# Second run of warm-up matmuls ahead of the expert phase, gated by a marker from the GpSimd queue

A Trainium2 kernel in raw Bass, reviewed for correctness before it was run.

## The reference

~~~python
import numpy as np
import jax
import jax.numpy as jnp
def _softmax(x, axis=-1):
    return jax.nn.softmax(x, axis=axis)
def _gelu(x):
    return jax.nn.gelu(x, approximate=True)
def _silu(x):
    return jax.nn.silu(x)
def _sigmoid(x):
    return jax.nn.sigmoid(x)
def _layernorm(x, axis=-1, eps=1e-05):
    m = jnp.mean(x, axis=axis, keepdims=True)
    v = jnp.var(x, axis=axis, keepdims=True)
    return (x - m) / jnp.sqrt(v + eps)
def _scatter_add(tgt, idx, src, axis=0):
    return tgt.at[idx].add(src)
def _segment_sum(src, seg, n):
    return jax.ops.segment_sum(src, seg, n)
kernel_name = 'mk_xattn_ffn_d1_seqx_r8_3459d7'
def setup_inputs(seed: int=0):
    np.random.seed(seed)
    _w = jnp.asarray
    def _rec_inputs():
        import jax
        import jax.numpy as jnp
        _rk = jax.random.key(seed)
        x = -0.0002928 + 1 * jax.random.normal(jax.random.fold_in(_rk, 1), (4, 256, 256), jnp.float32)
        _lenS = 256 - jax.random.randint(jax.random.fold_in(_rk, 7), (4,), 0, max(1, 256 // 4) + 1, jnp.int32)
        _lenS2 = 64 - jax.random.randint(jax.random.fold_in(_rk, 8), (4,), 0, max(1, 64 // 4) + 1, jnp.int32)
        _ctx_512P = jax.random.normal(jax.random.fold_in(_rk, 11), (4, 16, 64), jnp.float32)
        _ctx_512c = jax.random.dirichlet(jax.random.fold_in(_rk, 511), 0.3 * jnp.ones((16,), jnp.float32), (4, 64))
        _ctx_512t = jnp.einsum('bsk,bkd->bsd', _ctx_512c, _ctx_512P)
        _ctx_512t = _ctx_512t * jax.lax.rsqrt(jnp.mean(jnp.square(_ctx_512t)) + 1e-12) * 0.953939
        ctx_512 = 0.000227908 + 0.99994 * (_ctx_512t + 0.3 * jax.random.normal(jax.random.fold_in(_rk, 611), (4, 64, 64), jnp.float32))
        return (x, ctx_512)
    x, ctx_512 = _rec_inputs()
    def _L0_xattn_setup():
        import jax, jax.numpy as jnp
        import numpy as np
        B, S, L = (2, 128, 128)
        DIM_Q, H, K, D_C, D_CQ, R = (256, 16, 128, 64, 192, 64)
        def _rope_tables(seq_len, dim, dtype):
            inv_freq = 1.0 / 10000.0 ** (jnp.arange(0, dim, 2, dtype=dtype) / dim)
            t = jnp.arange(seq_len, dtype=dtype)
            freqs = t[:, None] * inv_freq[None, :]
            sin = jnp.repeat(jnp.sin(freqs), 2, axis=-1)
            cos = jnp.repeat(jnp.cos(freqs), 2, axis=-1)
            return (sin, cos)
        def _rotate_half(x):
            h = x.shape[-1] // 2
            return jnp.concatenate([-x[..., h:], x[..., :h]], axis=-1)
        key = jax.random.key(seed)
        ks = jax.random.split(key, 8)
        s_in = 1.0 / np.sqrt(DIM_Q)
        s_k = 1.0 / np.sqrt(K)
        s_cq = 1.0 / np.sqrt(D_CQ)
        s_c = 1.0 / np.sqrt(D_C)
        return {'hidden_q': jax.random.normal(ks[0], (B, S, DIM_Q), jnp.float32), 'kv_c': jax.random.normal(ks[1], (B, L, D_C), jnp.float32), 'Wq': jax.random.normal(ks[2], (H * K, DIM_Q), jnp.float32) * s_in, 'w_kc_q': jax.random.normal(ks[3], (H, K, D_CQ), jnp.float32) * s_k, 'w_kc_kv': jax.random.normal(ks[4], (H, K, D_C), jnp.float32) * s_k, 'W_qr': jax.random.normal(ks[5], (H, D_CQ, R), jnp.float32) * s_cq / np.sqrt(R), 'W_kr': jax.random.normal(ks[6], (H, D_C, R), jnp.float32) * s_c, 'Wo': jax.random.normal(ks[7], (DIM_Q, H * K), jnp.float32) * s_k}
    _L0_xattn_all = _L0_xattn_setup()
    _L0_xattn_in = {k: v for k, v in _L0_xattn_all.items() if k in ('Wq', 'w_kc_q', 'w_kc_kv', 'W_qr', 'W_kr', 'Wo')}
    del _L0_xattn_all
    def _L0_ffn_setup():
        import jax, jax.numpy as jnp
        import numpy as np
        from jax import lax
        E = 64
        H = 256
        I = 88
        G = 8
        TOPK_GROUP = 4
        K = 8
        B, S = (2, 256)
        N = B * S
        CAP = 2 * N * K // E
        SCALE = 2.5
        def _route(x, router_weight, e_bias):
            logits = x.astype(jnp.float32) @ router_weight.astype(jnp.float32).T
            scores = jax.nn.sigmoid(logits)
            sc = scores + e_bias
            n = x.shape[0]
            group_scores = lax.top_k(sc.reshape(n, G, E // G), 2)[0].sum(-1)
            grp_idx = lax.top_k(group_scores, TOPK_GROUP)[1]
            group_mask = jnp.zeros((n, G), jnp.float32).at[jnp.arange(n)[:, None], grp_idx].set(1.0)
            score_mask = jnp.repeat(group_mask, E // G, axis=1)
            masked = jnp.where(score_mask > 0, sc, 0.0)
            topk_idx = lax.top_k(masked, K)[1]
            topk_w = jnp.take_along_axis(scores, topk_idx, axis=1)
            topk_w = topk_w / (topk_w.sum(-1, keepdims=True) + 1e-20)
            return (topk_idx, topk_w * SCALE)
        def _moe_experts(x, topk_idx, topk_w, w_gate, w_up, w_down):
            n = x.shape[0]
            flat_e = topk_idx.reshape(-1)
            rows = jnp.repeat(jnp.arange(n), K)
            oh = jax.nn.one_hot(flat_e, E, dtype=jnp.int32)
            pos = jnp.cumsum(oh, axis=0) - oh
            pos = jnp.take_along_axis(pos, flat_e[:, None], axis=1)[:, 0]
            valid = (pos < CAP).astype(x.dtype)
            p = jnp.minimum(pos, CAP - 1)
            buf = jnp.zeros((E, CAP, H), x.dtype).at[flat_e, p].add(x[rows] * valid[:, None])
            g = jnp.einsum('ech,ehi->eci', buf, w_gate)
            u = jnp.einsum('ech,ehi->eci', buf, w_up)
            y = jnp.einsum('eci,eih->ech', jax.nn.silu(g) * u, w_down)
            y_tok = y[flat_e, p] * (topk_w.reshape(-1) * valid)[:, None]
            return jnp.zeros((n, H), x.dtype).at[rows].add(y_tok)
        def _shared_mlp(x, sh_gate, sh_up, sh_down):
            return jax.nn.silu(x @ sh_gate) * (x @ sh_up) @ sh_down
        key = jax.random.key(seed)
        ks = jax.random.split(key, 9)
        f32 = jnp.float32
        return {'hidden_states': jax.random.normal(ks[0], (B, S, H), f32), 'router_weight': jax.random.normal(ks[1], (E, H), f32) * (2.0 / H) ** 0.5, 'e_bias': jnp.zeros((E,), f32), 'w_gate': jax.random.normal(ks[2], (E, H, I), f32) * (1.0 / H) ** 0.5, 'w_up': jax.random.normal(ks[3], (E, H, I), f32) * (1.0 / H) ** 0.5, 'w_down': jax.random.normal(ks[4], (E, I, H), f32) * (1.0 / I) ** 0.5, 'sh_gate': jax.random.normal(ks[5], (H, I), f32) * (1.0 / H) ** 0.5, 'sh_up': jax.random.normal(ks[6], (H, I), f32) * (1.0 / H) ** 0.5, 'sh_down': jax.random.normal(ks[7], (I, H), f32) * (1.0 / I) ** 0.5}
    _L0_ffn_all = _L0_ffn_setup()
    _L0_ffn_in = {k: v for k, v in _L0_ffn_all.items() if k in ('router_weight', 'e_bias', 'w_gate', 'w_up', 'w_down', 'sh_gate', 'sh_up', 'sh_down')}
    del _L0_ffn_all
    return {'x': x, 'ctx_512': ctx_512, 'L0_xattn_Wq': _L0_xattn_in['Wq'], 'L0_xattn_w_kc_q': _L0_xattn_in['w_kc_q'], 'L0_xattn_w_kc_kv': _L0_xattn_in['w_kc_kv'], 'L0_xattn_W_qr': _L0_xattn_in['W_qr'], 'L0_xattn_W_kr': _L0_xattn_in['W_kr'], 'L0_xattn_Wo': _L0_xattn_in['Wo'], 'L0_ffn_router_weight': _L0_ffn_in['router_weight'], 'L0_ffn_e_bias': _L0_ffn_in['e_bias'], 'L0_ffn_w_gate': _L0_ffn_in['w_gate'], 'L0_ffn_w_up': _L0_ffn_in['w_up'], 'L0_ffn_w_down': _L0_ffn_in['w_down'], 'L0_ffn_sh_gate': _L0_ffn_in['sh_gate'], 'L0_ffn_sh_up': _L0_ffn_in['sh_up'], 'L0_ffn_sh_down': _L0_ffn_in['sh_down']}
def reference(x, ctx_512, L0_xattn_Wq, L0_xattn_w_kc_q, L0_xattn_w_kc_kv, L0_xattn_W_qr, L0_xattn_W_kr, L0_xattn_Wo, L0_ffn_router_weight, L0_ffn_e_bias, L0_ffn_w_gate, L0_ffn_w_up, L0_ffn_w_down, L0_ffn_sh_gate, L0_ffn_sh_up, L0_ffn_sh_down):
    import jax
    import jax.numpy as jnp
    def _L0_xattn_ref(hidden_q, kv_c, Wq, w_kc_q, w_kc_kv, W_qr, W_kr, Wo):
        import jax, jax.numpy as jnp
        import numpy as np
        B, S, L = (2, 128, 128)
        DIM_Q, H, K, D_C, D_CQ, R = (256, 16, 128, 64, 192, 64)
        def _rope_tables(seq_len, dim, dtype):
            inv_freq = 1.0 / 10000.0 ** (jnp.arange(0, dim, 2, dtype=dtype) / dim)
            t = jnp.arange(seq_len, dtype=dtype)
            freqs = t[:, None] * inv_freq[None, :]
            sin = jnp.repeat(jnp.sin(freqs), 2, axis=-1)
            cos = jnp.repeat(jnp.cos(freqs), 2, axis=-1)
            return (sin, cos)
        def _rotate_half(x):
            h = x.shape[-1] // 2
            return jnp.concatenate([-x[..., h:], x[..., :h]], axis=-1)
        b, s, _ = hidden_q.shape
        l = kv_c.shape[1]
        q_hk = (hidden_q @ Wq.T).reshape(b, s, H, K)
        q_big = jnp.einsum('bshk,hkq->bshq', q_hk, w_kc_q)
        sin, cos = _rope_tables(l, D_C, kv_c.dtype)
        kv_rope = kv_c * cos[None] + _rotate_half(kv_c) * sin[None]
        q_r = jnp.einsum('bshq,hqr->bhsr', q_big, W_qr)
        k_r = jnp.einsum('bld,hdr->bhlr', kv_rope, W_kr)
        scores = jnp.einsum('bhsr,bhlr->bhsl', q_r, k_r)
        attn = jax.nn.softmax(scores, axis=-1)
        ctx_c = jnp.einsum('bhsl,bld->bhsd', attn, kv_rope)
        ctx_lat = jnp.einsum('bhsd,hkd->bshk', ctx_c, w_kc_kv)
        out = ctx_lat.reshape(b, s, H * K) @ Wo.T
        return out
    def _L0_ffn_ref(hidden_states, router_weight, e_bias, w_gate, w_up, w_down, sh_gate, sh_up, sh_down):
        import jax, jax.numpy as jnp
        import numpy as np
        from jax import lax
        E = 64
        H = 256
        I = 88
        G = 8
        TOPK_GROUP = 4
        K = 8
        B, S = (2, 256)
        N = B * S
        CAP = 2 * N * K // E
        SCALE = 2.5
        def _route(x, router_weight, e_bias):
            logits = x.astype(jnp.float32) @ router_weight.astype(jnp.float32).T
            scores = jax.nn.sigmoid(logits)
            sc = scores + e_bias
            n = x.shape[0]
            group_scores = lax.top_k(sc.reshape(n, G, E // G), 2)[0].sum(-1)
            grp_idx = lax.top_k(group_scores, TOPK_GROUP)[1]
            group_mask = jnp.zeros((n, G), jnp.float32).at[jnp.arange(n)[:, None], grp_idx].set(1.0)
            score_mask = jnp.repeat(group_mask, E // G, axis=1)
            masked = jnp.where(score_mask > 0, sc, 0.0)
            topk_idx = lax.top_k(masked, K)[1]
            topk_w = jnp.take_along_axis(scores, topk_idx, axis=1)
            topk_w = topk_w / (topk_w.sum(-1, keepdims=True) + 1e-20)
            return (topk_idx, topk_w * SCALE)
        def _moe_experts(x, topk_idx, topk_w, w_gate, w_up, w_down):
            n = x.shape[0]
            flat_e = topk_idx.reshape(-1)
            rows = jnp.repeat(jnp.arange(n), K)
            oh = jax.nn.one_hot(flat_e, E, dtype=jnp.int32)
            pos = jnp.cumsum(oh, axis=0) - oh
            pos = jnp.take_along_axis(pos, flat_e[:, None], axis=1)[:, 0]
            valid = (pos < CAP).astype(x.dtype)
            p = jnp.minimum(pos, CAP - 1)
            buf = jnp.zeros((E, CAP, H), x.dtype).at[flat_e, p].add(x[rows] * valid[:, None])
            g = jnp.einsum('ech,ehi->eci', buf, w_gate)
            u = jnp.einsum('ech,ehi->eci', buf, w_up)
            y = jnp.einsum('eci,eih->ech', jax.nn.silu(g) * u, w_down)
            y_tok = y[flat_e, p] * (topk_w.reshape(-1) * valid)[:, None]
            return jnp.zeros((n, H), x.dtype).at[rows].add(y_tok)
        def _shared_mlp(x, sh_gate, sh_up, sh_down):
            return jax.nn.silu(x @ sh_gate) * (x @ sh_up) @ sh_down
        orig_shape = hidden_states.shape
        x = hidden_states.reshape(-1, H)
        topk_idx, topk_w = _route(x, router_weight, e_bias)
        moe_out = _moe_experts(x, topk_idx, topk_w.astype(x.dtype), w_gate, w_up, w_down)
        out = moe_out + _shared_mlp(x, sh_gate, sh_up, sh_down)
        return out.reshape(orig_shape)
    x = x + _L0_xattn_ref(_layernorm(x, axis=-1), ctx_512, L0_xattn_Wq, L0_xattn_w_kc_q, L0_xattn_w_kc_kv, L0_xattn_W_qr, L0_xattn_W_kr, L0_xattn_Wo)
    x = x + _L0_ffn_ref(_layernorm(x, axis=-1), L0_ffn_router_weight, L0_ffn_e_bias, L0_ffn_w_gate, L0_ffn_w_up, L0_ffn_w_down, L0_ffn_sh_gate, L0_ffn_sh_up, L0_ffn_sh_down)
    return x
_drawn_inputs = setup_inputs
def setup_inputs(seed=0):
    import zlib
    import numpy as np
    out = dict(_drawn_inputs(seed))
    spreads = {'L0_ffn_e_bias': (0.0, 0.1)}
    factors = {}
    for name, (base, spread) in spreads.items():
        noise = np.random.default_rng([zlib.crc32(name.encode()), seed]).standard_normal(out[name].shape)
        drawn = base * np.exp(spread * noise) if base else spread * noise
        out[name] = jnp.asarray(drawn.astype(out[name].dtype))
    for name, factor in factors.items():
        out[name] = (out[name] * factor).astype(out[name].dtype)
    return out
~~~

## The kernel before

This version passed the check below.

Parts that the change does not touch are left out, as marked.

~~~python
import concourse.bass as bass
from concourse import mybir
from contextlib import ExitStack
P = 128
BATCH, SEQ, DIM = 4, 256, 256
TOK = BATCH * SEQ
TILES = TOK // P
TPB = SEQ // P
KEYS, DC = 64, 64
HEADS, HK, DQ, RK = 16, 128, 192, 64
PAIRS = HEADS // 2
QC = 2
QP = DQ // QC
CH = DIM // P
EXP, GRP, EPG = 64, 8, 8
TOPG, TOPK, FF = 4, 8, 88
CAP = 128
SCALE = 2.5
EPS = 1e-5
OUTS = 4
WARM = 3
NSUM = 4
TABLE = [m % 4 if m < 48 else m % 3 if m < 60 else m % 2 for m in range(EXP)]
CLOSING = (3, 2, 0, 1)
BIG = 3.0e38
PICKED = 2048.0
FAR = CAP - PICKED
NOROW = 2.0 * EXP * CAP
ROW = DIM + EXP + 4
C_NUM = DIM + EXP
C_IDENT = 0
C_KEY = C_IDENT + P
C_TOK = C_KEY + EXP
C_COS = C_TOK + TILES
C_SIN = C_COS + DC
C_TRI = C_SIN + DC
C_ALL = C_TRI + P
def program(nc, a, out, dbg):
    f32, f16, u32 = mybir.dt.float32, mybir.dt.float16, mybir.dt.uint32
    ALU, ACT, AX = mybir.AluOpType, mybir.ActivationFunctionType, mybir.AxisListType
    ctx = ExitStack()
    with ctx:
        def sb(name, shape, dt=f32):
            return ctx.enter_context(nc.sbuf_tensor(name, shape, dt))
        def sem(name):
            return ctx.enter_context(nc.semaphore(name))
        xe_table = nc.dram_tensor("xe_table", (EXP * CAP, ROW), f32, kind="Internal").ap()
        sums = [nc.dram_tensor(f"sums{s}", (TOK + CAP, DIM), f32, kind="Internal").ap() for s in range(NSUM)]
        const = sb("const", [P, C_ALL])
        x = sb("x", [P, TILES, DIM])
        hn = sb("hn", [P, TILES, ROW])
        hnT = sb("hnT", [P, CH, TOK])
        bd = sb("bd", [P, BATCH, 2, KEYS])
        g_sb = sb("g_sb", [P, CH, BATCH, PAIRS, P])
        v_sb = sb("v_sb", [P, BATCH, PAIRS, DIM])
        region = sb("region", [P, 26624])
        small = sb("small", [P, 2048])
        near16 = sb("near16", [P, P], f16)
        ones16 = sb("ones16", [P, P], f16)
        def view(base, off, *dims):
            n = 1
            for d in dims:
                n *= d
            ap = base[:, off:off + n]
            if len(dims) == 2:
                ap = ap.rearrange("p (a b) -> p a b", b=dims[1])
            if len(dims) == 3:
                ap = ap.rearrange("p (a b c) -> p a b c", b=dims[1], c=dims[2])
            if len(dims) == 4:
                ap = ap.rearrange("p (a b c d) -> p a b c d", b=dims[1], c=dims[2], d=dims[3])
            return ap
        wkcq = view(region, 0, HEADS, QC, HK)
        wqr = view(region, 4096, HEADS, QC, RK)
        wkr = view(region, 6144, PAIRS, 2, DC)
# ... lines 75 to 77 left out
        wq = view(region, 12288, HEADS, DIM)
        wo = view(region, 16384, HEADS, DIM)
        c_sb = view(region, 20480, PAIRS, DIM)
        f_sb = view(region, 22528, PAIRS, DIM)
        ctx_sb = view(region, 24576, 2, DC)
        kvr = view(region, 24704, 2, 2 * DC)
        kvt = view(region, 24960, 2, DC)
        p_sb = view(region, 4864, 2, HEADS * KEYS)
        pt_sb = view(region, 6912, 2, PAIRS, P)
        WG = EPG * CH * 2 * FF
        WD = EPG * DIM
        WSLOTS = 4
        w_at = [12288, 12288 + WG + WD, 0, WG + WD]
        wgu_sb = [view(region, o, EPG, CH, 2 * FF) for o in w_at]
        wdn_sb = [view(region, o + WG, EPG, DIM) for o in w_at]
        h_sh = view(region, 22016, TOK)
        empty = view(region, 26240 - ROW, ROW)
        zeros = view(region, 26240, DIM)
        g_flat = g_sb[:, :, :, :, :].rearrange("p a b c d -> p (a b c d)")
        v_flat = v_sb[:, :, :, :].rearrange("p a b c -> p (a b c)")
        XS = 3
        xe = [view(g_flat, s * GRP * ROW, GRP, ROW) for s in range(XS)]
        xt = [view(v_flat, s * 512, 2, CH, CAP) for s in range(2)]
        sg = [view(v_flat, 1024 + s * 256, 2, FF) for s in range(2)]
        hw = [view(v_flat, 1536 + s * 256, 2, FF) for s in range(2)]
        ht = [view(v_flat, 2048 + s * 256, 2, CAP) for s in range(2)]
        YS = 4
        ysb = [view(v_flat, 2560 + s * 512, 2, DIM) for s in range(YS)]
        sg_sh = view(v_flat, 4608, 512)
        SLOT = GRP * ROW
        acc = [view(g_flat, 2 * SLOT, TILES, DIM), view(g_flat, SLOT, TILES, DIM), view(g_flat, 0, TILES, DIM),
               view(v_flat, 5120, TILES, DIM)]
        at = [0]
        def take(*dims):
            n = 1
            for d in dims:
                n *= d
            v = view(small, at[0], *dims)
            at[0] += n
            return v
        rmax, rsum = take(2, HEADS), take(2, HEADS)
        stats, mv = take(TILES, 6), take(TILES, 2)
        veps, lnv, rs0, rs1, rstd = take(TILES), take(TILES), take(TILES), take(TILES), take(TILES)
        ebias = take(EXP)
        el, sc = take(EXP), take(EXP)
        s0 = take(EXP + 1)
        pair = take(GRP, EPG * (EPG - 1) // 2)
        gsum = take(2 * GRP)
        top4 = take(2 * 8)
        msk = take(EXP)
        rep = take(EXP + 1)
        top8, key8 = take(8), take(TOPK)
        wsum = take(TILES)
        key, keys = take(EXP), take(EXP)
        shw = view(region, 25536, 2 * CH, FF)
        shd = view(region, 24064, DIM)
        rw = view(region, 25216, CH, EXP)
        pick16 = region[:, 24320:24576].bitcast(f16).rearrange("p (t e) -> p t e", e=EXP)
        assert at[0] <= 2048
        rows8 = sb("rows8", [P, TILES * TOPK], u32)
        ident = const[:, C_IDENT:C_IDENT + P]
        bank = [ctx.enter_context(nc.psum_tensor(f"bank{i}", [P, 512], f32)) for i in range(8)]
        names = ("ld_const ld_x ld_ctx ld_wqr0 ld_wqr1 ld_wkr ld_wkcq0 ld_wkcq1 ld_wq0 ld_wq1 ld_wkv ld_wo ld_router ld_sh ld_empty "
                 "wkr_zero filled zeroed ctx_roped bd_zero zero_ok num_ok prep_mm prep_act prep_dve stats1 rstd1 hn1 "
                 "scores nmax expd probs pt pt_sb attn x_ok stats2 rstd2 hn2 "
                 "hn2T hn2T_sb logits elog pick slot_read rows weights spread "
                 "sh_gu sh_act sh_h sh_dn sh_added "
                 "tx xt_ok gu silu h th ht_ok dn y_ok "
                 "added outd d_chain a_chain small_ok").split()
        S = {n: sem(n) for n in names}
        s_w = [sem(f"ld_expert{s}") for s in range(WSLOTS)]
        s_xe = [[sem(f"ld_rows{s}_{pr}") for pr in range(4)] for s in range(XS)]
        s_sum = [sem(f"summed{s}") for s in range(NSUM)]
        s_acc = [[sem(f"ld_sums{s}_{q}") for q in range(OUTS)] for s in range(NSUM)]
        def sums_after(m, s):
            return 16 * TABLE[:max(m, 0)].count(s)
        block = ctx.enter_context(nc.Block())
        TPV = 2 * PAIRS
        items = ([("A", n) for n in range(2)] + [("K", 0)] + [("E", n) for n in range(2)]
                 + [("C", n) for n in range(4)] + [("G", n) for n in range(12)]
                 + [("H", n) for n in range(4)] + [("G", n) for n in range(12, 16)]
                 + [("F", n) for n in range(4)] + [("V", n) for n in range(TPV)])
        NI = len(items)
        NV = NI - 4 - TPV
        bank_of = [n % 8 if n < NV else 4 + (n - NV) % 4 for n in range(NI)]
        by_act = [n < 13 or n % 2 == 0 for n, it in enumerate(items[:NV])]
        by_act += [j % 3 == 0 for j in range(4 + TPV)]
        def out_by(n):
            a = sum(by_act[:n + 1])
            return a, n + 1 - a
        def move_out(eng, kind, j, n, copy, done):
            b = bank[bank_of[n]]
            if kind == "K":
                eng.wait_ge(S["bd_zero"], 1)
                src = b[:, 0:256].rearrange("p (b k) -> p b k", b=BATCH)
                copy(bd[0:DC, :, 0, :], src[0:DC])
                copy(bd[DC:P, :, 1, :], src[DC:P]).then_inc(done, 1)
            if kind == "A":
                copy(a_sb[:, 4 * j:4 * j + 4, :], b[:, :].rearrange("p (a k) -> p a k", a=4)).then_inc(done, 1)
            if kind == "E":
                copy(e_sb[:, 8 * j:8 * j + 8, :], b[:, :].rearrange("p (h d) -> p h d", d=DC)).then_inc(done, 1)
            if kind == "C":
                copy(c_sb[:, 2 * j:2 * j + 2, :], b[:, :].rearrange("p (a m) -> p a m", a=2)).then_inc(done, 1)
            if kind == "F":
                copy(f_sb[:, 2 * j:2 * j + 2, :], b[:, :].rearrange("p (a m) -> p a m", a=2)).then_inc(done, 1)
            if kind == "H":
                copy(hnT[:, :, 2 * j * P:(2 * j + 2) * P],
                     b[:, :].rearrange("p (c m) -> p c m", c=CH)).then_inc(done, 1)
            if kind == "G":
                copy(g_sb[:, j % 2, :, j // 2, :], b[:, :].rearrange("p (b k) -> p b k", b=BATCH)).then_inc(done, 1)
            if kind == "V":
                copy(v_sb[:, 2 * (j % 2):2 * (j % 2) + 2, j // 2, :],
                     b[:, :].rearrange("p (b m) -> p b m", b=2)).then_inc(done, 1)
        @block.sync
        def _(sp):
            for j in range(2):
                hs = slice(8 * j, 8 * j + 8)
                sp.dma_start(wqr[0:QP, hs, :, :], a["wqr"][:, hs, :, :]).then_inc(S[f"ld_wqr{j}"], 16)
                sp.dma_start(wkcq[0:QP, hs, :, :], a["wkcq"][:, hs, :, :]).then_inc(S[f"ld_wkcq{j}"], 16)
                if j == 0:
                    sp.dma_start(ctx_sb[:, :, :], a["ctx"]).then_inc(S["ld_ctx"], 16)
                    sp.dma_start(const[:, :], a["const"]).then_inc(S["ld_const"], 16)
            sp.wait_ge(S["wkr_zero"], 1)
            for h2 in range(2):
                hs = slice(h2 * RK, (h2 + 1) * RK)
# ... lines 203 to 214 left out
            for i in range(EPG):
                sp.dma_start(xe_table[i * GRP * CAP:(i + 1) * GRP * CAP, :].rearrange("(s g) m -> s g m", g=GRP),
                             empty.unsqueeze(1).to_broadcast([P, GRP, ROW])).then_inc(S["filled"], 16)
            sp.wait_ge(S["zero_ok"], 1)
            for s in range(NSUM):
                sp.dma_start(sums[s].rearrange("(t p) m -> p t m", p=P),
                             zeros.unsqueeze(1).to_broadcast([P, TILES + 1, DIM])).then_inc(S["zeroed"], 16)
            def load_weights(n):
                i, pr = n // 4, n % 4
# ... lines 224 to 226 left out
            def load_rows(n):
# ... lines 228 to 230 left out
                sp.dma_start(xe[i % XS][:, gs, :], src[:, gs, :]).then_inc(s_xe[i % XS][pr], 16)
            sp.wait_ge(S["prep_mm"], NI)
            sp.dma_start(shd[0:FF, :], a["shd"]).then_inc(S["ld_sh"], 16)
            for n in range(3 * 4):
                load_weights(n)
            sp.wait_ge(S["attn"], TILES)
            for n in range(3 * 4, 4 * 4):
                load_weights(n)
            sp.wait_ge(S["spread"], 16 * TILES * TOPK)
            for n in range(4 * XS):
                load_rows(n)
            LAG = 3
            for n in range(EXP // 2):
                if n + 4 * WSLOTS < EXP // 2:
                    sp.wait_ge(S["dn"], n + 1)
                    load_weights(n + 4 * WSLOTS)
                m = n - LAG
                if m >= 0 and m + 4 * XS < EXP // 2:
                    for s in range(NSUM):
                        sp.wait_ge(s_sum[s], sums_after(2 * m + 2, s))
                    load_rows(m + 4 * XS)
            for s in CLOSING:
                for r in range(NSUM) if s != CLOSING[0] else ():
                    sp.wait_ge(s_sum[r], sums_after(EXP - EPG, r))
                sp.wait_ge(s_sum[s], sums_after(EXP, s))
                for q in range(OUTS):
                    ts = slice(q * TILES // OUTS, (q + 1) * TILES // OUTS)
                    sp.dma_start(acc[s][:, ts, :],
                                 sums[s][0:TOK, :].rearrange("(t p) m -> p t m", p=P)[:, ts, :]).then_inc(s_acc[s][q], 16)
            for q in range(OUTS):
                ts = slice(q * TILES // OUTS, (q + 1) * TILES // OUTS)
                sp.wait_ge(S["added"], (NSUM - 1) * OUTS + q + 1)
                sp.dma_start(out.rearrange("(t p) m -> p t m", p=P)[:, ts, :], x[:, ts, :]).then_inc(S["outd"], 16)
            sp.wait_ge(S["outd"], 16 * OUTS)
        @block.tensor
        def _(pe):
            mm, tr = nc.tensor.matmul, nc.tensor.transpose
            def settle(n):
                act, dve = out_by(n)
                pe.wait_ge(S["prep_act"], act)
                if dve:
                    pe.wait_ge(S["prep_dve"], dve)
            def scores(t):
                if t >= 2:
                    pe.wait_ge(S["expd"], t - 1)
                for half in range(2):
                    if t == 0:
                        settle(NV - 5 if half == 0 else NV - 1)
                    for c in range(CH):
                        last = mm(bank[2 * (t % 2) + half][:, :], hnT[:, c, t * P:(t + 1) * P],
                                  g_sb[:, c, t // TPB, 4 * half:4 * half + 4, :].rearrange("p a b -> p (a b)"),
                                  start=(c == 0), stop=(c == CH - 1))
                last.then_inc(S["scores"], 1)
            pe.wait_ge(S["bd_zero"], 1)
            for w in range(WARM):
                mm(bank[0][:, :], bd[:, 0].rearrange("p h k -> p (h k)"), bd[:, :, :, :].rearrange("p b h k -> p (b h k)"),
                   start=True, stop=True)
            seen = set()
            for n, (kind, j) in enumerate(items):
                b = bank[bank_of[n]]
                if n == NV:
                    scores(0)
                if n == NV + 8:
                    scores(1)
                if n >= 8:
                    settle(n - 8 if n < NV else max(n - 4, NV - 1))
                first = kind not in seen
                seen.add(kind)
                if kind == "K":
                    pe.wait_ge(S["ctx_roped"], 1)
                    pe.wait_ge(S["ld_const"], 16)
                    for c in range(2):
                        last = tr(b[:, c * P:(c + 1) * P], kvr[:, c, :], ident)
                if kind == "A":
                    pe.wait_ge(S[f"ld_wqr{j}"], 16)
                    pe.wait_ge(S[f"ld_wkcq{j}"], 16)
                    for q in range(4):
                        for c in range(QC):
                            for h2 in range(2):
                                h = 8 * j + 2 * q + h2
                                last = mm(b[h2 * RK:(h2 + 1) * RK, q * HK:(q + 1) * HK], wqr[0:QP, h, c, :],
                                          wkcq[0:QP, h, c, :], start=(c == 0), stop=(c == QC - 1))
                if kind == "E":
                    if first:
                        pe.wait_ge(S["ld_wkr"], 32)
                    settle(items.index(("A", j)))
                    for q in range(4):
                        p = 4 * j + q
                        last = mm(b[:, q * P:(q + 1) * P], a_sb[:, p, :], wkr[:, p, :, :].rearrange("p a d -> p (a d)"),
                                  start=True, stop=True)
                if kind == "C":
                    settle(items.index(("E", j // 2)))
                    pe.wait_ge(S[f"ld_wq{j // 2}"], 16)
                    for q in range(2):
                        for h2 in range(2):
                            h = 4 * j + 2 * q + h2
                            last = mm(b[h2 * DC:(h2 + 1) * DC, q * DIM:(q + 1) * DIM], e_sb[:, h, :], wq[:, h, :],
                                      start=True, stop=True)
                if kind == "F":
                    if first:
                        pe.wait_ge(S["ld_wkv"], 16)
                        pe.wait_ge(S["ld_wo"], 16)
                    for q in range(2):
                        for h2 in range(2):
                            h = 4 * j + 2 * q + h2
                            last = mm(b[h2 * DC:(h2 + 1) * DC, q * DIM:(q + 1) * DIM], wkv[:, h, :], wo[:, h, :],
                                      start=True, stop=True)
                if kind == "H":
                    pe.wait_ge(S["hn1"], 2 * j + 2)
                    for q in range(2):
                        for c in range(CH):
                            o = (c * 2 + q) * P
                            last = tr(b[:, o:o + P], hn[:, 2 * j + q, c * P:(c + 1) * P], ident)
                if kind == "G":
                    p, c = j // 2, j % 2
                    settle(items.index(("C", p // 2)))
                    last = mm(b[:, :], c_sb[:, p, c * P:(c + 1) * P],
                              bd[:, :, :, :].rearrange("p b h k -> p (b h k)"), start=True, stop=True)
                if kind == "V":
                    p, bp = j // 2, j % 2
                    for q in range(2):
                        last = mm(b[:, q * DIM:(q + 1) * DIM],
                                  bd[:, 2 * bp + q, :, :].rearrange("p h k -> p (h k)"),
                                  f_sb[:, p, :], start=True, stop=True)
                last.then_inc(S["prep_mm"], 1)
            def turn_probs(t):
                pe.wait_ge(S["probs"], t + 1)
# ... lines 358 to 366 left out
            def attend(t, half):
# ... lines 368 to 374 left out
                for p in range(4 * half, 4 * half + 4):
                    last = mm(bank[6][:, 0:DIM], pt_sb[:, t % 2, p, :], v_sb[:, t // TPB, p, :],
                              start=(p == 0), stop=(p == PAIRS - 1))
                return last
# ... lines 379 to 391 left out
            def route_logits(t):
# ... lines 393 to 395 left out
                for c in range(CH):
                    last = mm(bank[7][:, 256:256 + EXP], hnT[:, c, t * P:(t + 1) * P], rw[:, c, :],
                              start=(c == 0), stop=(c == CH - 1))
                last.then_inc(S["logits"], 1)
                routed[0] = t + 1
            def slot_numbers(t):
# ... lines 402 to 405 left out
                o = bank[6][:, 256:256 + EXP]
                last = mm(o, near16[:, :], pick16[:, t, :], start=True, stop=(t == 0))
                for q in range(t):
                    last = mm(o, ones16[:, :], pick16[:, q, :], start=False, stop=(q == t - 1))
                return last
            def shared_gate_up(half):
# ... lines 412 to 415 left out
                for gu in range(2):
                    for c in range(CH):
                        last = mm(bank[2 * half + gu][0:FF, :], shw[:, gu * CH + c, :],
                                  hnT[:, c, half * 512:(half + 1) * 512], start=(c == 0), stop=(c == CH - 1))
                last.then_inc(S["sh_gu"], 1)
# ... lines 421 to 437 left out
                last.then_inc(S["attn"], 1)
                if 1 <= t < TILES:
                    route_logits(t - 1)
            for t in range(TILES):
                if t % 4 == 0:
                    pe.wait_ge(S["sh_h"], t // 4 + 1)
                if t == 0:
                    pe.wait_ge(S["pt_sb"], 2 * TILES)
                b = bank[(4, 5, 2, 3)[t // 2]]
                last = mm(b[:, (t % 2) * DIM:(t % 2 + 1) * DIM], h_sh[0:FF, t * P:(t + 1) * P], shd[0:FF, :],
                          start=True, stop=True)
                if t % 2:
                    last.then_inc(S["sh_dn"], 1)
            def turn_rows(n):
                i, pr = n // 4, n % 4
                pe.wait_ge(s_xe[i % XS][pr], 16 * (i // XS + 1))
                if n >= 2:
                    pe.wait_ge(S["xt_ok"], n - 1)
                for q in range(2):
                    for c in range(CH):
                        last = tr(bank[n % 2][:, (q * CH + c) * P:(q * CH + c + 1) * P],
                                  xe[i % XS][:, 2 * pr + q, c * P:(c + 1) * P], ident)
                last.then_inc(S["tx"], 1)
            def gate_up(n):
                i, pr = n // 4, n % 4
                if pr == 0:
                    pe.wait_ge(s_w[i % WSLOTS], 16 * EPG * (i // WSLOTS + 1))
                pe.wait_ge(S["xt_ok"], n + 1)
                if n >= 2:
                    pe.wait_ge(S["h"], n - 1)
                for q in range(2):
                    for c in range(CH):
                        last = mm(bank[2 + n % 2][:, q * 2 * FF:(q + 1) * 2 * FF], xt[n % 2][:, q, c, :],
                                  wgu_sb[i % WSLOTS][:, 2 * pr + q, c, :], start=(c == 0), stop=(c == CH - 1))
                last.then_inc(S["gu"], 1)
            def turn_hidden(n):
                pe.wait_ge(S["h"], n + 1)
                if n >= 2:
                    pe.wait_ge(S["ht_ok"], n - 1)
                for q in range(2):
                    last = tr(bank[4 + n % 2][0:FF, q * CAP:(q + 1) * CAP], hw[n % 2][:, q, :], ident)
                last.then_inc(S["th"], 1)
            def down(n):
                i, pr = n // 4, n % 4
                pe.wait_ge(S["ht_ok"], n + 1)
                if n >= 2:
                    pe.wait_ge(S["y_ok"], n - 1)
                for q in range(2):
                    last = mm(bank[6 + n % 2][:, q * DIM:(q + 1) * DIM], ht[n % 2][0:FF, q, :],
                              wdn_sb[i % WSLOTS][0:FF, 2 * pr + q, :], start=True, stop=True)
                last.then_inc(S["dn"], 1)
            pe.wait_ge(S["sh_added"], TILES // 2)
            pe.wait_ge(S["slot_read"], TILES)
            NP = EXP // 2
            for n in range(NP + 3):
                if n < NP:
                    turn_rows(n)
                if 2 <= n < NP + 2:
                    turn_hidden(n - 2)
                if 1 <= n < NP + 1:
                    gate_up(n - 1)
                if n >= 3:
                    down(n - 3)
        @block.scalar
        def _(act):
            A = nc.scalar.activation
            nc.scalar.preload_act_table_set("natural_log_exp_and_others")
            def copy_out(o, i):
                return A(o, i, ACT.Copy)
            def rsqrt_seed(ts, ready, n, done):
                act.wait_ge(ready, n)
                A(lnv[:, ts], veps[:, ts], ACT.Ln, scale=-2.0).then_inc(S["a_chain"], 1)
                act.wait_ge(S["a_chain"], n)
                A(rs0[:, ts], lnv[:, ts], ACT.Exp, scale=-0.5).then_inc(done, 1)
            def exp_scores(t, h0=0, h1=HEADS):
                if h0 == 0:
                    act.wait_ge(S["nmax"], t + 1)
                    if t >= 2:
                        act.wait_ge(S["pt"], 2 * (t - 1))
                for h in range(h0, h1):
                    last = A(p_sb[:, t % 2, h * KEYS:(h + 1) * KEYS],
                             bank[2 * (t % 2) + h // 8][:, h % 8 * KEYS:(h % 8 + 1) * KEYS], ACT.Exp,
                             bias=rmax[:, t % 2, h:h + 1], accum_out=rsum[:, t % 2, h:h + 1])
                if h1 == HEADS:
                    last.then_inc(S["expd"], 1)
            for n, (kind, j) in enumerate(items):
                if n == 11:
                    rsqrt_seed(slice(0, TILES), S["stats1"], 1, S["rstd1"])
                if by_act[n]:
                    act.wait_ge(S["prep_mm"], n + 1)
                    move_out(act, kind, j, n, copy_out, S["prep_act"])
                if n >= NV and by_act[n]:
                    q = (n - NV) // 3
                    if q < 6:
                        exp_scores(q // 4, 4 * (q % 4), 4 * (q % 4) + 4)
            exp_scores(1, 8)
            for t in range(TILES + 1):
                if t < TILES:
                    for half in range(2):
                        act.wait_ge(S["pt"], 2 * t + half + 1)
                        if t >= 2:
                            act.wait_ge(S["attn"], t - 1)
                        A(pt_sb[:, t % 2, 4 * half:4 * half + 4, :],
                          bank[4 + half][:, :].rearrange("p (a b) -> p a b", b=P), ACT.Copy).then_inc(S["pt_sb"], 1)
                if t >= 1:
                    act.wait_ge(S["stats2"], t)
                    A(lnv[:, t - 1:t], veps[:, t - 1:t], ACT.Ln, scale=-2.0).then_inc(S["a_chain"], 1)
# ... lines 545 to 583 left out
            NP = EXP // 2
# ... lines 585 to 592 left out
        def _(dve):
            V = nc.vector
# ... lines 595 to 603 left out
            def after(value):
                dve.wait_ge(S["d_chain"], value)
            V.memset(bd[:, :, :, :], 0.0).then_inc(S["bd_zero"], 1)
            V.memset(wkr, 0.0).then_inc(S["wkr_zero"], 1)
            V.memset(zeros, 0.0).then_inc(S["zero_ok"], 1)
            V.memset(ones16[:, :], 1.0)
            V.memset(hn[:, :, C_NUM:ROW], 0.0)
# ... lines 611 to 620 left out
            for c in range(2):
# ... lines 622 to 625 left out
                last = V.tensor_copy(kvr[:, c, DC:2 * DC], kvr[:, c, 0:DC])
            last.then_inc(S["ctx_roped"], 1)
            def ln_stats(t):
                then(V.bn_stats(stats[:, t, :], x[:, t, :]))
# ... lines 630 to 637 left out
            then(last)
            V.tensor_scalar(veps, mv[:, :, 1], EPS, -0.5, ALU.add, ALU.mult).then_inc(S["stats1"], 1)
            dve.wait_ge(S["rstd1"], 1)
            refine(slice(0, TILES))
            for t in range(TILES):
                V.tensor_scalar(hn[:, t, 0:DIM], x[:, t, :], mv[:, t, 0:1], rstd[:, t:t + 1],
                                ALU.subtract, ALU.mult).then_inc(S["hn1"], 1)
            def softmax_max(t, half):
                if half == 0:
# ... lines 647 to 649 left out
                last = V.tensor_reduce(rmax[:, t % 2, 8 * half:8 * half + 8],
                                       bank[2 * (t % 2) + half][:, :].rearrange("p (h k) -> p h k", h=8),
                                       AX.X, ALU.max, negate=True)
                if half == 1:
                    last.then_inc(S["nmax"], 1)
            heads = p_sb.rearrange("p b (h k) -> p b h k", h=HEADS)
            for n, (kind, j) in enumerate(items):
                if not by_act[n]:
                    dve.wait_ge(S["prep_mm"], n + 1)
                    move_out(dve, kind, j, n, V.tensor_copy, S["prep_dve"])
                if n == NV:
                    softmax_max(0, 0)
# ... lines 662 to 671 left out
            for t in range(TILES + 3):
# ... lines 673 to 697 left out
                if pl is not None:
                    after(q)
                    V.tensor_scalar(rows8[:, pl * TOPK:(pl + 1) * TOPK], key8, -1.0, NOROW, ALU.mult, ALU.add
                                    ).then_inc(S["rows"], 1)
                if at1 is not None:
# ... lines 703 to 776 left out
                dve.wait_ge(S["sh_act"], half + 1)
                V.tensor_tensor(h_sh[0:FF, half * 512:(half + 1) * 512], sg_sh[0:FF, :], bank[2 * half + 1][0:FF, :],
                                ALU.mult).then_inc(S["sh_h"], 1)
            for j in range(TILES // 2):
                dve.wait_ge(S["sh_dn"], j + 1)
                b = bank[(4, 5, 2, 3)[j]]
                V.tensor_tensor(x[:, 2 * j:2 * j + 2, :], x[:, 2 * j:2 * j + 2, :],
                                b[:, :].rearrange("p (t m) -> p t m", t=2), ALU.add).then_inc(S["sh_added"], 1)
            def hidden(n):
                i, pr = n // 4, n % 4
                dve.wait_ge(S["silu"], n + 1)
                if n >= 2:
                    dve.wait_ge(S["th"], n - 1)
                for q in range(2):
                    g = 2 * pr + q
                    last = V.scalar_tensor_tensor(
                        hw[n % 2][:, q, :], sg[n % 2][:, q, :],
                        xe[i % XS][:, g, DIM + GRP * g + i:DIM + GRP * g + i + 1],
                        bank[2 + n % 2][:, (2 * q + 1) * FF:(2 * q + 2) * FF], ALU.mult, ALU.mult)
                last.then_inc(S["h"], 1)
            def y_out(n):
                dve.wait_ge(S["dn"], n + 1)
                for s in range(NSUM):
                    if sums_after(2 * (n - YS + 1), s) > 0:
                        dve.wait_ge(s_sum[s], sums_after(2 * (n - YS + 1), s))
                V.tensor_copy(ysb[n % YS], bank[6 + n % 2][:, :].rearrange("p (q m) -> p q m", q=2)
                              ).then_inc(S["y_ok"], 1)
            def add_sums(k, q):
                s, ts = CLOSING[k], slice(q * TILES // OUTS, (q + 1) * TILES // OUTS)
                dve.wait_ge(s_acc[s][q], 16)
                if k:
                    dve.wait_ge(S["added"], (k - 1) * OUTS + q + 1)
                V.tensor_tensor(x[:, ts, :], x[:, ts, :], acc[s][:, ts, :], ALU.add).then_inc(S["added"], 1)
            NP = EXP // 2
            for n in range(1, NP + 3):
                if n < NP + 1:
                    hidden(n - 1)
                if n >= 3:
                    y_out(n - 3)
                q = n - (NP + 3 - OUTS)
                if q >= 0:
                    add_sums(0, q)
            for k in range(1, NSUM):
                for q in range(OUTS):
                    add_sums(k, q)
        @block.gpsimd
        def _(pool):
            G = nc.gpsimd
            pool.wait_ge(S["filled"], 16 * EPG)
            for t in range(TILES):
                pool.wait_ge(S["rows"], t + 1)
                pool.wait_ge(S["weights"], t + 1)
                for m in range(t * TOPK, (t + 1) * TOPK):
                    G.indirect_dma_start(
                        out=xe_table[:, :], out_offset=bass.IndirectOffsetOnAxis(ap=rows8[:, m:m + 1], axis=0),
                        in_=hn[:, t, :], in_offset=None,
                        bounds_check=EXP * CAP - 1, oob_is_err=False).then_inc(S["spread"], 16)
            pool.wait_ge(S["zeroed"], 16 * NSUM)
            for n in range(EXP // 2):
                i, pr = n // 4, n % 4
                pool.wait_ge(S["y_ok"], n + 1)
                for q in range(2):
                    m = 2 * n + q
                    s = TABLE[m]
                    if sums_after(m, s):
                        pool.wait_ge(s_sum[s], sums_after(m, s))
                    G.indirect_dma_start(
                        out=sums[s][:, :],
                        out_offset=bass.IndirectOffsetOnAxis(
                            ap=xe[i % XS][:, 2 * pr + q, C_NUM:C_NUM + 1].bitcast(u32), axis=0),
                        in_=ysb[n % YS][:, q, :], in_offset=None, compute_op=ALU.add).then_inc(s_sum[s], 16)
def constants():
    import numpy as np
    c = np.zeros((P, C_ALL), np.float32)
    c[:, C_IDENT:C_IDENT + P] = np.eye(P)
    e = np.arange(EXP)
    c[:, C_KEY:C_KEY + EXP] = NOROW - ((e % EPG) * GRP * CAP + e // EPG) - GRP * PICKED
    c[:, C_TOK:C_TOK + TILES] = np.arange(P)[:, None] + P * np.arange(TILES)
    inv = (1.0 / np.float32(10000.0) ** (np.arange(0, DC, 2, dtype=np.float32) / np.float32(DC))).astype(np.float32)
    fr = np.arange(KEYS, dtype=np.float32)[:, None] * inv[None, :]
    cos, sin = np.repeat(np.cos(fr), 2, -1), np.repeat(np.sin(fr), 2, -1)
    sin[:, :DC // 2] *= -1.0
    c[:, C_COS:C_COS + DC] = np.tile(cos, (P // KEYS, 1))
    c[:, C_SIN:C_SIN + DC] = np.tile(sin, (P // KEYS, 1))
    c[:, C_TRI:C_TRI + P] = np.triu(np.ones((P, P)), 1) - PICKED * np.eye(P)
    return c
def empty_row():
    import numpy as np
    r = np.zeros((P, ROW), np.float32)
    r[:, C_NUM] = (TOK + np.arange(P)).astype(np.uint32).view(np.float32)
    return r
def kernel(**inputs):
    import numpy as np
    import concourse.bacc as bacc
    from concourse.bass_utils import run_bass_kernel_spmd
    v = {k.removeprefix("L0_"): np.asarray(a) for k, a in inputs.items()}
    def pack(w):
        e, r, c = w.shape
        return w.reshape(GRP, EPG, r // P, P, c).transpose(1, 3, 0, 2, 4)
    gate, up = pack(v["ffn_w_gate"]), pack(v["ffn_w_up"])
    d = {
        "x": v["x"].reshape(TOK, DIM),
        "ctx": v["ctx_512"].reshape(2, P, DC).transpose(1, 0, 2),
        "const": constants(),
        "empty": empty_row(),
        "wq": v["xattn_Wq"].reshape(HEADS, HK, DIM).transpose(1, 0, 2),
        "wkcq": v["xattn_w_kc_q"].reshape(HEADS, HK, QC, QP).transpose(3, 0, 2, 1),
# ... lines 884 to 888 left out
        "ebias": np.tile(v["ffn_e_bias"].reshape(1, EXP), (P, 1)),
# ... lines 890 to 896 left out
    for name, arr in d.items():
        arr = np.ascontiguousarray(arr)
        arrays[f"in_{name}"] = arr
        aps[name] = nc.dram_tensor(f"in_{name}", arr.shape, mybir.dt.float32, kind="ExternalInput").ap()
    out = nc.dram_tensor("out", (TOK, DIM), mybir.dt.float32, kind="ExternalOutput").ap()
# ... lines 902 to 905 left out
~~~

## The change

The TensorEngine stands idle while the routed rows are scattered to `xe_table` and read back, so its clock falls before the expert matmuls start. The change turns the start-up warm-up loop into a helper, `warm(count)`. It is called with 3 at the start as before, and with 10 just before the expert loop. A small GpSimd memset placed six scatters before the end raises `near_spread`, so that the second run starts shortly before the first expert rows arrive.

~~~diff
--- before.py
+++ after.py
@@ -17,9 +17,8 @@
 CAP = 128
 SCALE = 2.5
 EPS = 1e-5
 OUTS = 4
-WARM = 3
 NSUM = 4
 TABLE = [m % 4 if m < 48 else m % 3 if m < 60 else m % 2 for m in range(EXP)]
 CLOSING = (3, 2, 0, 1)
 BIG = 3.0e38
@@ -127,8 +126,9 @@
         msk = take(EXP)
         rep = take(EXP + 1)
         top8, key8 = take(8), take(TOPK)
         wsum = take(TILES)
+        mark_sb = take(1)
         key, keys = take(EXP), take(EXP)
         shw = view(region, 25536, 2 * CH, FF)
         shd = view(region, 24064, DIM)
         rw = view(region, 25216, CH, EXP)
@@ -137,9 +137,9 @@
         rows8 = sb("rows8", [P, TILES * TOPK], u32)
         ident = const[:, C_IDENT:C_IDENT + P]
         bank = [ctx.enter_context(nc.psum_tensor(f"bank{i}", [P, 512], f32)) for i in range(8)]
         names = ("ld_const ld_x ld_ctx ld_wqr0 ld_wqr1 ld_wkr ld_wkcq0 ld_wkcq1 ld_wq0 ld_wq1 ld_wkv ld_wo ld_router ld_sh ld_empty "
-                 "wkr_zero filled zeroed ctx_roped bd_zero zero_ok num_ok prep_mm prep_act prep_dve stats1 rstd1 hn1 "
+                 "wkr_zero near_spread filled zeroed ctx_roped bd_zero zero_ok num_ok prep_mm prep_act prep_dve stats1 rstd1 hn1 "
                  "scores nmax expd probs pt pt_sb attn x_ok stats2 rstd2 hn2 "
                  "hn2T hn2T_sb logits elog pick slot_read rows weights spread "
                  "sh_gu sh_act sh_h sh_dn sh_added "
                  "tx xt_ok gu silu h th ht_ok dn y_ok "
@@ -280,12 +280,14 @@
                         last = mm(bank[2 * (t % 2) + half][:, :], hnT[:, c, t * P:(t + 1) * P],
                                   g_sb[:, c, t // TPB, 4 * half:4 * half + 4, :].rearrange("p a b -> p (a b)"),
                                   start=(c == 0), stop=(c == CH - 1))
                 last.then_inc(S["scores"], 1)
+            def warm(count):
+                for w in range(count):
+                    mm(bank[0][:, :], bd[:, 0].rearrange("p h k -> p (h k)"),
+                       bd[:, :, :, :].rearrange("p b h k -> p (b h k)"), start=True, stop=True)
             pe.wait_ge(S["bd_zero"], 1)
-            for w in range(WARM):
-                mm(bank[0][:, :], bd[:, 0].rearrange("p h k -> p (h k)"), bd[:, :, :, :].rearrange("p b h k -> p (b h k)"),
-                   start=True, stop=True)
+            warm(3)
             seen = set()
             for n, (kind, j) in enumerate(items):
                 b = bank[bank_of[n]]
                 if n == NV:
@@ -487,8 +489,10 @@
                               wdn_sb[i % WSLOTS][0:FF, 2 * pr + q, :], start=True, stop=True)
                 last.then_inc(S["dn"], 1)
             pe.wait_ge(S["sh_added"], TILES // 2)
             pe.wait_ge(S["slot_read"], TILES)
+            pe.wait_ge(S["near_spread"], 1)
+            warm(10)
             NP = EXP // 2
             for n in range(NP + 3):
                 if n < NP:
                     turn_rows(n)
@@ -826,8 +830,10 @@
             for t in range(TILES):
                 pool.wait_ge(S["rows"], t + 1)
                 pool.wait_ge(S["weights"], t + 1)
                 for m in range(t * TOPK, (t + 1) * TOPK):
+                    if m == TILES * TOPK - 6:
+                        G.memset(mark_sb, 0.0).then_inc(S["near_spread"], 1)
                     G.indirect_dma_start(
                         out=xe_table[:, :], out_offset=bass.IndirectOffsetOnAxis(ap=rows8[:, m:m + 1], axis=0),
                         in_=hn[:, t, :], in_offset=None,
                         bounds_check=EXP * CAP - 1, oob_is_err=False).then_inc(S["spread"], 16)
~~~

## The check

The check is the build for the chip, then a run in the instruction-level simulator with its race detector on. The run must end, and the outputs must be finite and agree with the reference within bounds. The ways it can end:

A. it passes
B. a data race: two accesses to the same memory (SBUF, PSUM or DRAM) that nothing orders, a PSUM bank conflict among them
C. a semaphore race: a wait that different increments can meet, or an increment or clear that is not ordered with a wait and can change what the wait sees
D. deadlock or hang: instructions wait on each other for ever, whether the build finds the cycle, the simulator stops, or the run times out
E. NaN or inf turns up in an output or on the way
F. wrong values: finite, but they differ from the reference by more than the check allows
G. a read of memory that was never written or still holds another tile's data, or an access out of bounds
H. the build refuses the kernel: no space, an operand or instruction that the hardware rules do not allow, or a check of the builder such as low-precision accumulation
I. the chip stops the program with an error

## The review, before the run

**Bank 0, the place that deserves the least trust.** `warm(10)` writes all of `bank[0]` over 128 partitions and 512 columns. It runs earlier than the first `turn_rows(0)` did, because it no longer sits behind the `s_xe` wait. Any reader of bank 0 that only that wait had covered would now race.

- The earlier users of bank 0 are the start-up warm-up, the prep items, the scores of even tiles, and gate/up half 0, which writes `bank[2 * half + gu]`, that is banks 0 and 1.
- The DVE softmax reads come earlier in DVE order than its `sh_added` increments.
- ACT reads bank 0 for the score exponentials and for the shared gate. `sg_sh` must be complete before `sh_act`. DVE waits `S["sh_act"], half + 1` and then raises `sh_h`.
- PE waits `sh_h`, then `sh_added >= 4`, before the new code. So every ACT and DVE read of bank 0 is ordered before the first new write, with no help from `s_xe`.
- The visible attention, logits, slot and shared-down outputs use banks 2 to 7. The transposed-hidden step is in lines left out, but its DVE or ACT reader must also finish before the shared gate/up, which reads `hnT`.

**After the warm-up.** `turn_rows(0)` writes bank 0 next, on the same engine and in order. The old start-up code already had this shape: warm-up matmuls into bank 0, then item 0 into bank 0. Its four transposes at `(q * CH + c) * P` cover columns 0 to 511, so no warm-up value survives to be copied into `xt`. Each warm matmul has `start=True, stop=True`, so no accumulation group is left open. The copy of bank 0 into `xt` waits for `tx`, which is raised after the transposes.

**Operand `bd`.** It is its own SBUF tensor, and no visible view aliases it. It is fully zeroed by the memset, then partly overwritten by item K (n = 2, moved by ACT). PE has since passed `prep_act` counts far beyond that item, through `settle`. Nothing visible writes `bd` later. Its values are finite, so the discarded products are finite too.

**`near_spread`.** The only increment is under `if m == TILES * TOPK - 6`, so m = 58. The last tile t = 7 covers m = 56 to 63, so the branch is taken exactly once. The only wait is `pe.wait_ge(S["near_spread"], 1)`. One producer, one increment and no clear means no ambiguity.

**Deadlock.** Pool reaches m = 58 after `filled`, `rows >= 8` and `weights >= 8`. `filled` comes from SP stores issued before SP's `prep_mm` wait. `rows` and `weights` come from the DVE routing work, whose slot matmuls PE has already issued: PE has just waited `slot_read >= TILES`. In the old version PE already depended on all 64 scatters through `load_rows` and `spread >= 16 * 64`. The new wait needs only a prefix of that chain, so it adds no cycle.

**`mark_sb`.** `take(1)` sits after `wsum`. Summing the takes puts it at offset 834, with `key` and `keys` moving to 835 and 899 and the total at 963, under the 2048 assert. Every offset stays a multiple of four bytes for f32. `s0` and `rep` are already 65 wide, so odd offsets were in use before. Pool is its only writer and nothing reads it. The operand is `[128, 1]` in SBUF, legal for a GpSimd memset.

**Pool stream.** The memset touches neither `hn`, `rows8` nor `xe_table`, and the scatter count on `spread` stays 64 × 16. It promises nothing about completed scatters. That is harmless, because the warm matmuls read no scattered data and `turn_rows` keeps its own `s_xe` wait.

**Build.** `WARM` is removed and its visible use is replaced. `warm` is defined before both calls and uses `mm` from the same scope. One more semaphore leaves the kernel below the 256 on the core, of which some are reserved. Matmul shapes are unchanged: 128×128 stationary, 512 columns of output, one bank.

**Numerics.** No value that reaches an output is computed differently.

A 94%, B 2%, C 0.5%, D 1%, E 0.5%, F 0.5%, G 0.5%, H 0.8%, I 0.2%.

Forecast: A

## The result

The version passed the check.

## An earlier try

An earlier version of this change failed with a semaphore race:

~~~text
SemaphoreRace: PE (I-938) waits for semaphore $147 spread >= 928, which can be met by Pool (I-3174) (incremented it to 16), Pool (I-3177) (incremented it to 32), Pool (I-3180) (incremented it to 48), Pool (I-3183) (incremented it to 64), Pool (I-3186) (incremented it to 80), Pool (I-3189) (incremented it to 96), Pool (I-3192) (incremented it to 112), Pool (I-3195) (incremented it to 128), Pool (I-3200) (incremented it to 144), Pool (I-3203) (incremented it to 160), Pool (I-3206) (incremented it to 176), Pool (I-3209) (incremented it to 192), Pool (I-3212) (incremented it to 208), Pool (I-3215) (incremented it to 224), Pool (I-3218) (incremented it to 240), Pool (I-3221) (incremented it to 256), Pool (I-3226) (incremented it to 272), Pool (I-3229) (incremented it to 288), Pool (I-3232) (incremented it to 304), Pool (I-3235) (incremented it to 320), Pool (I-3238) (incremented it to 336), Pool (I-3241) (incremented it to 352), Pool (I-3244) (incremented it to 368), Pool (I-3247) (incremented it to 384), Pool (I-3252) (incremented it to 400), Pool (I-3255) (incremented it to 416), Pool (I-3258) (incremented it to 432), Pool (I-3261) (incremented it to 448), Pool (I-3264) (incremented it to 464), Pool (I-3267) (incremented it to 480), Pool (I-3270) (incremented it to 496), Pool (I-327 [cut]
~~~

From that version to this one:

~~~diff
--- before.py
+++ after.py
@@ -12,19 +12,18 @@
 QC = 2
 QP = DQ // QC
 CH = DIM // P
 EXP, GRP, EPG = 64, 8, 8
 TOPG, TOPK, FF = 4, 8, 88
 CAP = 128
 SCALE = 2.5
 EPS = 1e-5
 OUTS = 4
-WARM = 3
 NSUM = 4
 TABLE = [m % 4 if m < 48 else m % 3 if m < 60 else m % 2 for m in range(EXP)]
 CLOSING = (3, 2, 0, 1)
 BIG = 3.0e38
 PICKED = 2048.0
 FAR = CAP - PICKED
 NOROW = 2.0 * EXP * CAP
 ROW = DIM + EXP + 4
 C_NUM = DIM + EXP
@@ -122,29 +121,30 @@
         el, sc = take(EXP), take(EXP)
         s0 = take(EXP + 1)
         pair = take(GRP, EPG * (EPG - 1) // 2)
         gsum = take(2 * GRP)
         top4 = take(2 * 8)
         msk = take(EXP)
         rep = take(EXP + 1)
         top8, key8 = take(8), take(TOPK)
         wsum = take(TILES)
+        mark_sb = take(1)
         key, keys = take(EXP), take(EXP)
         shw = view(region, 25536, 2 * CH, FF)
         shd = view(region, 24064, DIM)
         rw = view(region, 25216, CH, EXP)
         pick16 = region[:, 24320:24576].bitcast(f16).rearrange("p (t e) -> p t e", e=EXP)
         assert at[0] <= 2048
         rows8 = sb("rows8", [P, TILES * TOPK], u32)
         ident = const[:, C_IDENT:C_IDENT + P]
         bank = [ctx.enter_context(nc.psum_tensor(f"bank{i}", [P, 512], f32)) for i in range(8)]
         names = ("ld_const ld_x ld_ctx ld_wqr0 ld_wqr1 ld_wkr ld_wkcq0 ld_wkcq1 ld_wq0 ld_wq1 ld_wkv ld_wo ld_router ld_sh ld_empty "
-                 "wkr_zero filled zeroed ctx_roped bd_zero zero_ok num_ok prep_mm prep_act prep_dve stats1 rstd1 hn1 "
+                 "wkr_zero near_spread filled zeroed ctx_roped bd_zero zero_ok num_ok prep_mm prep_act prep_dve stats1 rstd1 hn1 "
                  "scores nmax expd probs pt pt_sb attn x_ok stats2 rstd2 hn2 "
                  "hn2T hn2T_sb logits elog pick slot_read rows weights spread "
                  "sh_gu sh_act sh_h sh_dn sh_added "
                  "tx xt_ok gu silu h th ht_ok dn y_ok "
                  "added outd d_chain a_chain small_ok").split()
         S = {n: sem(n) for n in names}
         s_w = [sem(f"ld_expert{s}") for s in range(WSLOTS)]
         s_xe = [[sem(f"ld_rows{s}_{pr}") for pr in range(4)] for s in range(XS)]
         s_sum = [sem(f"summed{s}") for s in range(NSUM)]
@@ -280,19 +280,19 @@
                         last = mm(bank[2 * (t % 2) + half][:, :], hnT[:, c, t * P:(t + 1) * P],
                                   g_sb[:, c, t // TPB, 4 * half:4 * half + 4, :].rearrange("p a b -> p (a b)"),
                                   start=(c == 0), stop=(c == CH - 1))
                 last.then_inc(S["scores"], 1)
             def warm(count):
                 for w in range(count):
                     mm(bank[0][:, :], bd[:, 0].rearrange("p h k -> p (h k)"),
                        bd[:, :, :, :].rearrange("p b h k -> p (b h k)"), start=True, stop=True)
             pe.wait_ge(S["bd_zero"], 1)
-            warm(WARM)
+            warm(3)
             seen = set()
             for n, (kind, j) in enumerate(items):
                 b = bank[bank_of[n]]
                 if n == NV:
                     scores(0)
                 if n == NV + 8:
                     scores(1)
                 if n >= 8:
                     settle(n - 8 if n < NV else max(n - 4, NV - 1))
@@ -484,20 +484,20 @@
                 pe.wait_ge(S["ht_ok"], n + 1)
                 if n >= 2:
                     pe.wait_ge(S["y_ok"], n - 1)
                 for q in range(2):
                     last = mm(bank[6 + n % 2][:, q * DIM:(q + 1) * DIM], ht[n % 2][0:FF, q, :],
                               wdn_sb[i % WSLOTS][0:FF, 2 * pr + q, :], start=True, stop=True)
                 last.then_inc(S["dn"], 1)
             pe.wait_ge(S["sh_added"], TILES // 2)
             pe.wait_ge(S["slot_read"], TILES)
-            pe.wait_ge(S["spread"], 16 * (TILES * TOPK - 6))
-            warm(6)
+            pe.wait_ge(S["near_spread"], 1)
+            warm(10)
             NP = EXP // 2
             for n in range(NP + 3):
                 if n < NP:
                     turn_rows(n)
                 if 2 <= n < NP + 2:
                     turn_hidden(n - 2)
                 if 1 <= n < NP + 1:
                     gate_up(n - 1)
                 if n >= 3:
@@ -825,18 +825,20 @@
                     add_sums(k, q)
         @block.gpsimd
         def _(pool):
             G = nc.gpsimd
             pool.wait_ge(S["filled"], 16 * EPG)
             for t in range(TILES):
                 pool.wait_ge(S["rows"], t + 1)
                 pool.wait_ge(S["weights"], t + 1)
                 for m in range(t * TOPK, (t + 1) * TOPK):
+                    if m == TILES * TOPK - 6:
+                        G.memset(mark_sb, 0.0).then_inc(S["near_spread"], 1)
                     G.indirect_dma_start(
                         out=xe_table[:, :], out_offset=bass.IndirectOffsetOnAxis(ap=rows8[:, m:m + 1], axis=0),
                         in_=hn[:, t, :], in_offset=None,
                         bounds_check=EXP * CAP - 1, oob_is_err=False).then_inc(S["spread"], 16)
             pool.wait_ge(S["zeroed"], 16 * NSUM)
             for n in range(EXP // 2):
                 i, pr = n // 4, n % 4
                 pool.wait_ge(S["y_ok"], n + 1)
                 for q in range(2):
~~~

## Which parts matter

Each of these was run through the same check:

- the change without its part at lines 491 to 491 (from `NP = EXP // 2`) of the kernel before: passed the check
- the change without its part at lines 830 to 830 (from `G.indirect_dma_start(`) of the kernel before: deadlocked ("DeadlockException: Deadlock detected! / simulate(): machine quiescent with 47 timeline(s) still parked — deadlock: /   core 0 I-133: parked on SemWait { wait: SyncWait { sync_type: semaphore, id: 161, ant_name: Some("dn"), wait_mode: sem_ge_imm, wait_value: Some(1), wait_reg: None }, receive_overhead_ns: 0 }")

## Why

**The signal.** The PE waits `pe.wait_ge(S["near_spread"], 1)`. The only increment sits under `if m == TILES * TOPK - 6`, so m = 58. Tile t = 7 covers m = 56 to 63, so it fires once. With one increment and no clear, no other instruction can meet the wait.

The earlier try decides this point. There the PE waited on `spread` for `16 * (TILES * TOPK - 6)`, that is 928. All 64 scatters raise `spread` by 16, and Pool waits for none of them before it issues the next. The value 928 is 58 increments out of 64, so it does not name which ones. The tool refused it: "waits for semaphore $147 spread >= 928, which can be met by Pool (I-3174) ...". By contrast, SP's `sp.wait_ge(S["spread"], 16 * TILES * TOPK)` asks for 1024, the full total, and needs every one. The Trainium skill's page "DMA: Bandwidth & Descriptors" describes the hardware side: DMAs in flight on one semaphore fill a partial count together, and an intermediate value does not tell which bytes have landed.

The marker gives up any claim about data. It says only that Pool has reached m = 58 in its stream. That is enough, because `warm` reads `bd` alone and `turn_rows` keeps its own `s_xe` wait.

**No deadlock.** In PE order the new wait follows `sh_added` and `slot_read` and precedes `turn_rows`. Pool reaches m = 58 after `filled`, `rows` 8 and `weights` 8. None of these needs the expert matmuls that the new wait holds back. PE already depended on all 64 scatters through SP's `spread` wait and `load_rows`.

The run without the memset shows the slip. Nothing then raises `near_spread`, so PE stops before its expert loop and `down(0)` is never issued. The printed waiter is parked on `dn` >= 1. In the code shown, SP's `sp.wait_ge(S["dn"], n + 1)` at n = 0 fits: it comes after the row loads in SP order, and the holder is PE's `down`.

**Bank 0.** `warm(10)` overwrites the whole bank before the `s_xe` wait. In the code shown, its last earlier use is half 0 of the shared gate/up, whose gate result PE writes to bank 0 and ACT reads. DVE waits `S["sh_act"]` before it raises `sh_h`; PE waits `sh_h` before the shared down matmuls; and `S["sh_added"], TILES // 2` then covers all four of DVE's additions. The ACT read itself is in lines left out, and the race detector's pass agrees with this chain. A warm-up placed between that gate/up and PE's first `sh_h` wait, or on a bank still being read, would lack that order (not run). Afterwards the four transposes of `turn_rows(0)` rewrite columns 0 to 511, on the same engine.

**Operand and scratch.** `bd` is zeroed whole, then partly filled by item K, whose copy PE has long since settled. `mark_sb` is one column at offset 834 of `small`. The takes end at 963, under the assert of 2048.

**Which parts carry weight.** Without the PE wait and `warm(10)`, the kernel passes. So the marker is harmless alone, and the second warm-up is not needed for correct values. The memset is needed only because the wait exists.

**Not settled.** No run shown gives a time, so whether ten matmuls or the sixth scatter from the end is a good choice is open. The earlier try also used `warm(6)`; nothing ties the race to that count.

## On a chip

A simulator pass does not show that the warm-up has its effect: the Trainium skill's page "TensorE: Matmul & The Clock Gate" describes a free-running activity window of about 3.4 µs, so whether the array is warm at the first expert matmul depends on phase and on the gap after `warm(10)`. By the code, a different delay between the marker and the arriving rows changes only time, since `turn_rows` still waits on `s_xe`. No chip run is shown.

## The review in hindsight

The forecast of A was right. The deciding steps were the count on `near_spread` ("One producer, one increment and no clear means no ambiguity") and the remark that the marker "promises nothing about completed scatters"; the earlier try's race shows that 928 on `spread` would not have named the completed scatters either. The bank 0 chain through `sh_act`, `sh_h` and `sh_added` was traced without leaning on the `s_xe` wait, which was the right test, because the new write comes before that wait. The score exponentials' read of bank 0 is shown in `exp_scores`, but ACT's read for the shared gate and the transposed-hidden reader are in lines left out and were inferred. The review says so only for the second; the pass agrees with both. The deadlock argument named the correct dependency, and the run without the memset shows what happens when the one increment is missing. No real flaw is found.

## What to carry to other kernels

When one engine should act on the progress of a series of DMAs that share a semaphore and are issued without waiting for one another, do not wait for part of the total: different increments can make it up, and the race detector refused it here. The partial waits on `s_sum` in this kernel pass, and there Pool waits for the earlier increments before it issues the next DMA on that semaphore. Wait for the full total, or raise a separate semaphore once from the issuing engine if only a timing hint is needed, and then check that nothing downstream takes that hint as a sign that data has landed. When filler work writes a real PSUM bank, find the bank's last reader and check that the waits already passed cover it.
